# A change to a kernel

A Trainium2 kernel in raw Bass. Each change is traced through the code before it is run; then its result is given, and at the end why.

## The inputs

From the reference program:

~~~python
kernel_name = 'mk_adj_preln_d2_adj_r2_5b7474'
_drawn_inputs = setup_inputs
def setup_inputs(seed: int=0):
    np.random.seed(seed)
    _w = jnp.asarray
    def _rec_inputs():
        import jax
        import jax.numpy as jnp
        _gk = jax.random.key(seed)
        x = -0.000929 + 1 * jax.random.normal(jax.random.fold_in(_gk, 1), (4096, 128), jnp.float32)
        _w = (1.0 + jnp.arange(4096, dtype=jnp.float32)) ** (-0.5)
        _w = _w / _w.mean()
        _pij = jnp.clip(0.000976562 * _w[:, None] * _w[None, :], 0.0, 1.0)
        _a = jax.random.uniform(jax.random.fold_in(_gk, 2), (4096, 4096)) < _pij
        adj = _a.astype(jnp.int32)
        return (x, adj)
    x, adj = _rec_inputs()
    def _L0_gnn_setup():
        import jax, jax.numpy as jnp
        import numpy as np
        NEG_INF = -9000000000000000.0
        ALPHA = 0.2
        key = jax.random.key(seed)
        k1, k2, k3, k4 = jax.random.split(key, 4)
        N, F_IN, H, D = (4096, 128, 4, 32)
        h = jax.random.normal(k1, (N, F_IN), dtype=jnp.float32)
        adj = jax.random.randint(k2, (N, N), 0, 2, dtype=jnp.int32)
        W = jax.random.normal(k3, (F_IN, H * D), dtype=jnp.float32) * (1.0 / np.sqrt(F_IN))
        a = jax.random.normal(k4, (1, H, 2 * D), dtype=jnp.float32)
        return {'h': h, 'adj': adj, 'W': W, 'a': a}
    _L0_gnn_all = _L0_gnn_setup()
    _L0_gnn_in = {k: v for k, v in _L0_gnn_all.items() if k in ('W', 'a')}
    del _L0_gnn_all
    def _L1_gnn_setup():
        import jax, jax.numpy as jnp
        import numpy as np
        from jax import lax
        N = 4096
        D = 128
        CHUNK = 128
        key = jax.random.key(seed)
        k1, k2 = jax.random.split(key)
        x = jax.random.normal(k1, (N, D), dtype=jnp.float32)
        adj = jax.random.randint(k2, (N, N), 0, 2, dtype=jnp.int32)
        return {'x': x, 'adj': adj}
    _L1_gnn_all = _L1_gnn_setup()
    _L1_gnn_in = {k: v for k, v in _L1_gnn_all.items() if k in ()}
    del _L1_gnn_all
    return {'x': x, 'adj': adj, 'L0_gnn_W': _L0_gnn_in['W'], 'L0_gnn_a': _L0_gnn_in['a']}
def setup_inputs(seed=0):
    import zlib
    import numpy as np
    out = dict(_drawn_inputs(seed))
    spreads = {}
    factors = {}
    for name, (base, spread) in spreads.items():
        noise = np.random.default_rng([zlib.crc32(name.encode()), seed]).standard_normal(out[name].shape)
        drawn = base * np.exp(spread * noise) if base else spread * noise
        out[name] = jnp.asarray(drawn.astype(out[name].dtype))
    for name, factor in factors.items():
        out[name] = (out[name] * factor).astype(out[name].dtype)
    return out
~~~

## The kernel

This version passes the check below. Parts that the changes do not touch are left out, as marked.

~~~python
import itertools
from contextlib import ExitStack
import concourse.bass as bass
from concourse import mybir
F32 = mybir.dt.float32
I32 = mybir.dt.int32
I16 = mybir.dt.int16
BF16 = mybir.dt.bfloat16
F16 = mybir.dt.float16
ALU = mybir.AluOpType
ACT = mybir.ActivationFunctionType
AX = mybir.AxisListType.X
# ... lines 13 to 23 left out
def general_path(nc, x, adj, W, a, out):
# ... lines 25 to 33 left out
    with ExitStack() as top:
        def sb(name, shape, dt=F32):
            return top.enter_context(nc.sbuf_tensor(name, shape, dt))
        ps = top.enter_context(nc.psum_tensor("ps", [P, 8, 512], F32))
# ... lines 38 to 310 left out
class Plan:
    def __init__(self, tiles):
        self.batches = edge_batches(tiles)
        self.units = [u for b in self.batches for u in b]
        self.n, self.nb = len(self.units), len(self.batches)
        self.unit0, self.size, self.at, self.block0, self.free_after = [], [], [], [], []
# ... lines 317 to 319 left out
        for k, batch in enumerate(self.batches):
            size = sum(u[5] for u in batch)
            self.unit0.append(un)
# ... lines 323 to 339 left out
        for k, batch in enumerate(self.batches):
# ... lines 341 to 347 left out
        self.batch_of_unit = [k for k, b in enumerate(self.batches) for _ in b]
    def steps(self, k):
        u = self.batches[min(k, self.nb - 1)][0]
        return u[4] - 1 if flat(u) else 0
    def wide(self, k):
        return self.batches[min(k, self.nb - 1)][0][3] + 7 + self.steps(k)
    def third(self, k, heads):
        batch = self.batches[k]
# ... lines 356 to 358 left out
    def tiles(self, k):
        return sorted({u[0] for j in self.whole(k) for u in self.batches[j]})
def edge_path(nc, x, adj, W, a, out, top, missed):
# ... lines 362 to 367 left out
    plan = Plan(T)
    RING = plan.ring
    NV, NB, NBT = plan.n, plan.blocks, plan.nb
# ... lines 371 to 376 left out
    ps = top.enter_context(nc.psum_tensor("psf", [P, 8, 512], F32))
# ... lines 378 to 389 left out
    def edge_attention():
      with ExitStack() as ctx:
# ... lines 392 to 395 left out
        U = max(len(b) for b in plan.batches)
        XW = max(len(b) * (plan.wide(k) + plan.third(k, H)) for k, b in enumerate(plan.batches))
        SK = max(sum(u[5] for u in b) * b[0][3] for b in plan.batches)
        UK = max(len(b) * b[0][3] for b in plan.batches)
# ... lines 400 to 429 left out
        part = sbl("part", [P, max(len(b) * b[0][4] for b in plan.batches)])
# ... lines 431 to 439 left out
        assert max(b[0][3] for b in plan.batches[2:]) <= HALO and SCANNED * H <= P
# ... lines 441 to 449 left out
        wsel = sbl("wsel", [P, max(len(b) * b[0][3] for b in plan.batches if 8 * b[0][4] > b[0][3])])
# ... lines 451 to 458 left out
        ag = sbl("ag", [P, 2, U, D + H])
        den = sbl("den", [P, U, H])
        hp = sbl("hp_f", [P, U, D])
        ex = sbl("ex", [P, U, D])
        dnone = sbl("dnone", [P, U, P], BF16)
        h1b = sbl("h1b", [P, U, D])
        mwh = sbl("mwh", [P, D + H])
        mwh3 = sbl("mwh3", [P, 3, D + H], BF16)
        stats = sbl("stats", [P, 8, 6])
        agg = sbl("agg", [P, T, 2])
        veps = sbl("veps", [P, T])
        rstd = sbl("rstd", [P, T])
        half = sbl("half", [P, T])
        bias = sbl("bias", [P, T])
        wx = OQ[:, 12:14, :].rearrange("p a b -> p (a b)")[:, 0:WX]
        abc = OQ[:, 8:10, :].rearrange("p a b -> p (a b)")
        wa = OQ[:, 10:12, :].rearrange("p a b -> p (a b)").rearrange("p (h s d) -> p h s d", h=H, s=2)
        w_in, x_in = sem("w_in"), [sem(f"x_in{c}") for c in range(4)]
        adj_in = [sem(f"adj_in{b}") for b in range(NA)]
        packed, words_used, words_summed = sem("packed"), sem("words_used"), sem("words_summed")
        consts, pchain, chain = sem("consts"), sem("pchain"), sem("chain")
        packw_ready, wx_ready = sem("packw_ready"), sem("wx_ready")
        var0_ready, rstd0_ready, c0_ready = sem("var0_ready"), sem("rstd0_ready"), sem("c0_ready")
        tr0_done, hT_ready, mm0_done, whx_ready = sem("tr0_done"), sem("hT_ready"), sem("mm0_done"), sem("whx_ready")
        wh_stored, ident_ready, summed, c0_pool = sem("wh_stored"), sem("ident_ready"), sem("summed"), sem("c0_pool")
        mean_done, mean_ready, s_copied = sem("mean_done"), sem("mean_ready"), sem("s_copied")
        mean_split = sem("mean_split")
        x_ready, off_done, r_ready, xb_ready = sem("x_ready"), sem("off_done"), sem("r_ready"), sem("xb_ready")
        mid_ready, near_ready = sem("mid_ready"), sem("near_ready")
        none_ready, dnone_ready = sem("none_ready"), sem("dnone_ready")
        sel_read, sel_done, oqt_done, oq_ready, idx_ready = sem("sel_read"), sem("sel_done"), sem("oqt_done"), sem("oq_ready"), sem("idx_ready")
        gathered = [sem(f"gathered{b}") for b in range(2)]
        e2_ready, rowe_done, max_ready, mback_done = sem("e2_ready"), sem("rowe_done"), sem("max_ready"), sem("mback_done")
        lr_ready, lines_done, ends_ready, mline_ready, mline_done = (sem("lr_ready"), sem("lines_done"), sem("ends_ready"),
                                                                     sem("mline_ready"), sem("mline_done"))
        d_ready, p_ready, g_ready, agg_done = sem("d_ready"), sem("p_ready"), sem("g_ready"), sem("agg_done")
        ag_ready = sem("ag_ready")
        keep_ready, keep_turned, keep_copied, keep_stored, flags_in = (sem("keep_ready"), sem("keep_turned"), sem("keep_copied"),
                                                                       sem("keep_stored"), sem("flags_in"))
        hp_ready, ex_ready, var1_ready, rstd1_ready = sem("hp_ready"), sem("ex_ready"), sem("var1_ready"), sem("rstd1_ready")
        h1_ready, h1_stored = sem("h1_ready"), sem("h1_stored")
        above_mean, last_h1_ready = sem("above_mean"), sem("last_h1_ready")
        block = ctx.enter_context(nc.Block("edges0"))
        oq_n = [0]
        for k in range(NBT):
            oq_n.append(oq_n[-1] + -(-plan.size[k] // 8) + (k >= 2))
        gat_need, tot = [], [0, 0]
        for k in range(NBT):
            tot[k % 2] += 16 * plan.size[k]
            gat_need.append(tot[k % 2])
        NWH = sum(len(tile_rows(wh_table, t, t + 4)) for t in range(0, T, 4))
        POINTS = 4
# ... lines 511 to 517 stand in the diff
                return plan.last[0] + 1
            part = TAKE[k] * (j + 1) // POINTS if k < len(TAKE) and (k or j >= 2) else 0
            tiles = sum(TAKE[:k]) + part
            return plan.last[min(tiles, T - 1)] + 1
        def words_done(k, j):
# ... lines 523 to 529 stand in the diff
            sp.dma_start(abc[:, :], a.rearrange("o h k -> o (h k)").broadcast_to([P, 2 * D])).then_inc(w_in, 16)
            def load_adj(m):
                if m >= NA:
                    sp.wait_ge(packed, (m - NA) // 2 + 1)
                t, c = m // 2, (m % 2) * (N // 2)
                (_, rows), = tile_rows(adj, t, t + 1)
                sp.dma_start(adjt[:, m % NA, :], rows[:, 0, c:c + N // 2]).then_inc(adj_in[m % NA], 16)
            for c in range(4):
                for ts, rows in tile_rows(x, c * T // 4, (c + 1) * T // 4):
                    sp.dma_start(xs[:, ts, :], rows).then_inc(x_in[c], 16)
                if c in (1, 2):
                    load_adj(c - 1)
            for m in range(2, 2 * T):
                load_adj(m)
            sp.wait_ge(packed, T)
            line = keep_table.rearrange("(o n) e -> o (n e)", o=1)
            loads = 0
            for f, (lo, hi) in enumerate(FLAGS):
                sp.wait_ge(keep_copied, f + 1)
                sp.dma_start(keep_table[lo:hi, :], keepT[0:hi - lo, f, :]).then_inc(keep_stored, 16)
                sp.wait_ge(keep_stored, 16 * (f + 1))
                for c in range(lo, hi, 30):
                    d = min(c + 30, hi)
                    sp.dma_start(flags[:, c * P:d * P], line[:, c * P:d * P].broadcast_to([P, (d - c) * P])).then_inc(flags_in, 16)
                    loads += 1
            sp.wait_ge(flags_in, 16 * loads)
        @block.gpsimd
        def _(pool):
            ch = Chain(pool, pchain)
            ch.step(nc.gpsimd.memset(ident[:, :], 0.0))
            nc.gpsimd.affine_select(out=ident[:, :], in_=ident[:, :], compare_op=ALU.not_equal, fill=1.0,
                                    base=0, pattern=[[-1, P]], channel_multiplier=1).then_inc(ident_ready, 1)
            nc.gpsimd.memset(half[:, :], -0.5).then_inc(consts, 1)
            for k in range(BITS):
                nc.gpsimd.memset(maskk[:, k:k + 1], (1 << (9 + k)) + C - 1).then_inc(consts, 1)
            ch.step(nc.gpsimd.iota(cnum[:, :], pattern=[[1, C]], base=0, channel_multiplier=0,
                                   allow_small_or_imprecise_dtypes=True))
            nc.gpsimd.tensor_scalar(cnum[:, :], cnum[:, :], 2.0 ** -12, None, ALU.mult).then_inc(consts, 1)
            nc.gpsimd.memset(ones_b[:, :], 2.0 ** -13).then_inc(consts, 1)
            nc.gpsimd.iota(qpos[:, :], pattern=[[P, MAXB]], base=0, channel_multiplier=1,
                           allow_small_or_imprecise_dtypes=True).then_inc(consts, 1)
            nc.gpsimd.iota(iota[:, :], pattern=[[1, P]], base=1, channel_multiplier=0,
                           allow_small_or_imprecise_dtypes=True).then_inc(consts, 1)
            nc.gpsimd.iota(iota2[:, :], pattern=[[2, MAXB * P]], base=1, channel_multiplier=0,
                           allow_small_or_imprecise_dtypes=True).then_inc(consts, 1)
            nc.gpsimd.iota(slots[:, :], pattern=[[1, 32]], base=0, channel_multiplier=0,
                           allow_small_or_imprecise_dtypes=True).then_inc(consts, 1)
            nc.gpsimd.iota(rown[:, :], pattern=[[0, 1]], base=1, channel_multiplier=1,
                           allow_small_or_imprecise_dtypes=True).then_inc(consts, 1)
            nc.gpsimd.memset(avg[:, :], 1.0 / N).then_inc(consts, 1)
            ch.step(nc.gpsimd.memset(tri[:, :], 1.0))
            ch.step(nc.gpsimd.affine_select(out=tri[:, :], in_=tri[:, :], compare_op=ALU.is_ge, fill=0.0,
# ... lines 582 to 627 left out
        def _(act):
# ... lines 629 to 669 left out
            def distances(k):
                for u in range(len(plan.batches[k])):
                    at, B = plan.off[k][u] * P, plan.batches[k][u][5]
                    act.wait_ge(mid_ready, k + 1)
                    if k:
                        act.wait_ge(r_ready, plan.unit0[k])
# ... lines 676 to 683 left out
                    nc.scalar.copy(OQ[:, plan.at[k] + j:plan.at[k] + j + nb, :],
                                   ps[:, 5 - 2 * ((oq_n[k] + j // 8) % 2), :].bitcast(BF16)[:, 0:nb * P].rearrange("p (b q) -> p b q", q=P)
                                   ).then_inc(oq_ready, 1)
            def stops_out(k):
                if k >= 2:
                    n, R = oq_n[k + 1] - 1, plan.size[k] * H
                    act.wait_ge(oqt_done, n + 1)
                    if k >= 4:
                        act.wait_ge(mline_ready, k - 3)
                    nc.scalar.activation(stops[0:R, k % 2, :].rearrange("p (f c) -> p f c", f=2),
                                         ps[0:R, 5 - 2 * (n % 2), :].bitcast(BF16)[:, 0:6 * P].rearrange("p (f c) -> p f c", f=2)[:, :, P - HALO:2 * P + HALO],
                                         ACT.Copy, scale=-BIG).then_inc(oq_ready, 1)
            def exponentials(k):
                for j in plan.whole(k):
                    act.wait_ge(d_ready, j + 1)
                    bl = slice(plan.at[j], plan.at[j] + plan.size[j])
                    nc.scalar.activation(G[:, bl, D:D + H], dq[:, bl, :], ACT.Exp).then_inc(p_ready, 1)
            def elus(k):
                tl = plan.tiles(k)
                if tl:
                    act.wait_ge(hp_ready, k)
                    nc.scalar.activation(ex[:, 0:len(tl), :], hp[:, 0:len(tl), :], ACT.Exp).then_inc(ex_ready, 1)
            def sums_out(k, part=slice(None)):
                for j, t in list(enumerate(plan.tiles(k)))[part]:
                    act.wait_ge(agg_done, t + 1)
                    if k - 2 >= 1:
                        act.wait_ge(hp_ready, k - 2)
                    nc.scalar.copy(ag[:, k % 2, j, :], ps[:, 6 + t % 2, 0:D + H]).then_inc(ag_ready, 1)
            def h1_out(f):
                tl = plan.tiles(f)
                if tl:
                    act.wait_ge(rstd1_ready, f)
                    if f == NBT - 1:
                        rows_h = E2[:, 0:len(tl) * D].rearrange("p (t d) -> p t d", d=D)
                    else:
                        rows_h = h1b[:, 0:len(tl), :]
                        if f >= 2:
                            act.wait_ge(h1_stored, 16 * (f - 1))
                    for j, t in enumerate(tl):
                        if f == NBT - 1:
                            if j < len(tl) // 2:
                                act.wait_ge(above_mean, j + 1)
                                nc.scalar.activation(rows_h[:, j, :], rows_h[:, j, :], ACT.Copy, scale=rstd[:, t:t + 1]).then_inc(last_h1_ready, 1)
                        else:
                            nc.scalar.activation(rows_h[:, j, :], xs[:, t, :], ACT.Relu, bias=bias[:, t:t + 1],
                                                 scale=rstd[:, t:t + 1]).then_inc(h1_ready, 1)
                    if f == NBT - 1:
                        act.wait_ge(last_h1_ready, len(tl))
                    else:
                        act.wait_ge(h1_ready, tl[-1] + 1)
                    (_, rows), = tile_rows(h1_table, tl[0], tl[-1] + 1)
                    act.dma_start(rows, rows_h).then_inc(h1_stored, 16)
            sum_words_to(words_done(-1, POINTS - 1))
            for k in range(NBT + 1):
                if k in (NBT - 2, NBT):
                    f = (k - NBT + 2) // 2
                    act.wait_ge(keep_turned, f + 1)
                    nb = FLAGS[f][1] - FLAGS[f][0]
                    nc.scalar.copy(keepT[0:nb, f, :], ps[0:nb, 0, :].bitcast(BF16)[:, f * P:(f + 1) * P]).then_inc(keep_copied, 1)
                if k < NBT:
                    distances(k)
                elus(k - 3)
                diagonals(k - 2)
                sum_words_to(words_done(k, 0))
                exponentials(k - 2)
                if k < NBT:
                    one_hots(k)
                sum_words_to(words_done(k, 1))
                if k == 1:
                    act.wait_ge(wh_stored, 16 * NWH)
                    act.wait_ge(mean_done, 1)
                    nc.scalar.copy(mwh[:, 0:D], ps[:, 7, 0:D]).then_inc(mean_ready, 1)
                sum_words_to(words_done(k, 2))
                sums_out(k - 2)
                if k < NBT:
                    stops_out(k)
                sum_words_to(words_done(k, 3))
                if k < NBT:
                    h1_out(k - 3)
            exponentials(NBT - 1)
            diagonals(NBT - 1)
            sums_out(NBT - 1, slice(0, 2))
            elus(NBT - 2)
            sums_out(NBT - 1, slice(2, None))
            h1_out(NBT - 3)
            elus(NBT - 1)
            h1_out(NBT - 2)
            h1_out(NBT - 1)
            act.wait_ge(h1_stored, 16 * (NBT - 1))
        @block.tensor
        def _(pe):
            def pack(t):
                if t >= 2:
                    pe.wait_ge(words_summed, t - 1)
                o = ps[:, t % 2, :]
                for k in range(BITS):
                    m = 2 * t + k // 4
                    if k % 4 == 0:
                        pe.wait_ge(adj_in[m % NA], 16 * (m // NA + 1))
                    bits = adjt[:, m % NA, (k % 4) * C:(k % 4 + 1) * C].bitcast(F16).rearrange("p (c h) -> p c h", h=2)[:, :, 0]
                    nc.tensor.matmul(o, packw[:, k, :], bits, start=(k == 0), stop=False)
                nc.tensor.matmul(o, ones_b[:, :], cnum[:, :], start=False, stop=True).then_inc(packed, 1)
            def means():
                pe.wait_ge(summed, T // 4 - 1)
                for k in range(4):
                    last = nc.tensor.matmul(ps[:, 7, 0:D], avg[:, :], whsum[:, k, :], start=(k == 0), stop=(k == 3))
                last.then_inc(mean_done, 1)
            pe.wait_ge(ident_ready, 1)
            pe.wait_ge(wx_ready, 2)
            for g in range(T // 4 + 1):
# ... lines 794 to 823 left out
            def offsets(k):
                nu, K = len(plan.batches[k]), plan.batches[k][0][3]
# ... lines 826 to 830 left out
            def max_back(k):
# ... lines 832 to 835 left out
                elif plan.whole(k):
                    pe.wait_ge(max_ready, k)
                    nblk = 0
                    for j in plan.whole(k):
                        for u, unit in enumerate(plan.batches[j]):
# ... lines 841 to 846 left out
            def select(k):
# ... lines 848 to 850 left out
                for u, unit in enumerate(plan.batches[k]):
                    pe.wait_ge(r_ready, plan.unit0[k] + u + 1)
# ... lines 853 to 875 left out
            def to_lines(out, tile, S, one):
                flat = lambda b: tile[:, b:b + S, :].rearrange("p b h -> p (b h)")
                for b in range(3):
                    last = nc.tensor.transpose(out[:, b * P:(b + 1) * P], flat(b), one[:, :])
                return last
            def end_lines(k):
                if k >= 2:
                    n, S = oq_n[k + 1] - 1, plan.size[k]
                    pe.wait_ge(ends_ready, k - 1)
                    pe.wait_ge(oq_ready, n - 1)
                    for f in range(2):
                        last = to_lines(ps[0:S * H, 5 - 2 * (n % 2), :].bitcast(BF16)[:, 3 * f * P:3 * (f + 1) * P], ends[:, k % 2, f, :, :],
                                        S, identb)
                    last.then_inc(oqt_done, 1)
            def score_lines(k):
                S = plan.size[k]
                pe.wait_ge(lr_ready, k - 1)
                to_lines(ps[0:S * H, 4, 0:3 * P], ee[:, k % 2, :, :], S, ident).then_inc(lines_done, 1)
            def scores_by_row(j):
                if j >= 2:
                    return score_lines(j)
                Kj = plan.batches[j][0][3]
                pe.wait_ge(e2_ready, j + 1)
                pe.wait_ge(oq_ready, oq_n[j + 1])
                for u, unit in enumerate(plan.batches[j]):
                    for b in range(unit[5]):
                        o = plan.off[j][u] + b
                        last = nc.tensor.matmul(ps[:, 4, u * Kj * H:(u + 1) * Kj * H], OQ[:, plan.at[j] + o, :],
                                                E2[:, o * Kj * H:(o + 1) * Kj * H], start=(b == 0), stop=(b == unit[5] - 1))
                last.then_inc(rowe_done, 1)
            def aggregate(k, part=slice(None)):
                tl = plan.tiles(k)
                if tl:
                    pe.wait_ge(oq_ready, oq_n[k] + -(-plan.size[k] // 8))
                for t in tl[part]:
                    pe.wait_ge(g_ready, t + 1)
                    if t >= 2:
                        pe.wait_ge(ag_ready, t - 1)
                    blocks = [plan.at[j] + plan.off[j][u] + b for j in plan.whole(k)
                              for u, unit in enumerate(plan.batches[j]) if unit[0] == t for b in range(unit[5])]
                    for n, b in enumerate(blocks):
                        nc.tensor.matmul(ps[:, 6 + t % 2, 0:D + H], OQ[:, b, :], G[:, b, 0:D + H], start=(n == 0), stop=False)
                    if t == 0:
                        pe.wait_ge(mean_split, 1)
                    pe.wait_ge(dnone_ready, t + 1)
                    for h in range(3):
                        last = nc.tensor.matmul(ps[:, 6 + t % 2, 0:D + H], dnone[:, t - tl[0], :], mwh3[:, h, :], start=False, stop=(h == 2))
                    last.then_inc(agg_done, 1)
            def turn_flags(f):
                lo, hi = FLAGS[f]
                pe.wait_ge(keep_ready, f + 1)
                pe.wait_ge(words_summed, T - 1)
                nc.tensor.transpose(ps[0:hi - lo, 0, :].bitcast(BF16)[:, f * P:(f + 1) * P], keep[:, lo:hi], identb[:, :]).then_inc(keep_turned, 1)
            for k in range(NBT + 2):
                if k in (NBT - 2, NBT):
                    turn_flags((k - NBT + 2) // 2)
                if k < NBT:
                    offsets(k)
                if k:
                    pack_to(words_free(k - 1, 3))
                if k <= NBT:
                    max_back(k - 2)
                if k < NBT:
                    select(k)
                    turn(k)
                if k == 0:
                    means()
                pack_to(words_free(k, 0))
                pack_to(words_free(k, 1))
                if k == NBT:
                    aggregate(k - 2, slice(0, 3))
                    scores_by_row(k - 1)
                    aggregate(k - 2, slice(3, 5))
                    max_back(k - 1)
                    aggregate(k - 2, slice(5, None))
                else:
                    aggregate(k - 2)
                    if k < NBT:
                        end_lines(k)
                    if 0 <= k - 1 < NBT:
                        scores_by_row(k - 1)
                pack_to(words_free(k, 2))
        @block.vector
        def _(dve):
            ch = Chain(dve, chain)
            step = ch.step
            V = nc.vector
            def mark(ins):
                ch.n += 1
                ins.then_inc(chain, 1)
                return ch.n
            def need(n):
                dve.wait_ge(chain, n)
            def apart(ins):
                n = mark(ins)
                yield
                need(n)
            def together(*stages):
                stages = list(stages)
                while stages:
                    stages = [st for st in stages if next(st, True) is None]
            def spread(ap, n, k):
                return ap.rearrange("p (b o) -> p b o", o=1).broadcast_to([P, n, k])
            dve.wait_ge(ident_ready, 1)
            for k in range(BITS):
                V.tensor_scalar(packw[:, k, :], ident[:, :], float(1 << (8 + k)), None, ALU.mult).then_inc(packw_ready, 1)
            V.tensor_copy(identb[:, :], ident[:, :]).then_inc(packw_ready, 1)
            dve.wait_ge(w_in, 32)
            ab = abc[:, :].rearrange("p (h s d) -> p h s d", h=H, s=2)
            for k in range(2):
                n = mark(V.tensor_tensor(wa[:, :, k, :], ab[:, :, k, :], wx[:, 0:D].rearrange("p (h d) -> p h d", h=H), ALU.mult))
            need(n)
            V.tensor_reduce(wx[:, D:D + H], wa[:, :, 1, :], AX, ALU.add).then_inc(wx_ready, 1)
            V.tensor_reduce(wx[:, D + H:D + 2 * H], wa[:, :, 0, :], AX, ALU.add).then_inc(wx_ready, 1)
            V.memset(mwh[:, D:D + H], 1.0).then_inc(mean_ready, 1)
            V.memset(ee[:, :, :, :], 0.0)
            V.memset(ends[:, :, :, :, :], 0.0)
            for c in range(4):
                dve.wait_ge(x_in[c], 16 * len(tile_rows(x, c * T // 4, (c + 1) * T // 4)))
                ts = range(c * T // 4, (c + 1) * T // 4)
                for t in ts:
                    n = mark(V.bn_stats(stats[:, t % 8, :], xs[:, t, :]))
                need(n)
                for t in ts:
                    n = mark(V.bn_aggr(agg[:, t, :], stats[:, t % 8, :]))
                need(n)
                g = slice(ts[0], ts[-1] + 1)
                V.tensor_scalar(veps[:, g], agg[:, g, 1], EPS, None, ALU.add).then_inc(var0_ready, 1)
                for t in ts[POOL_LN:]:
                    last = V.tensor_scalar(hn[:, t, :], xs[:, t, :], agg[:, t, 0:1], 0.0, ALU.subtract, ALU.max)
                last.then_inc(c0_ready, 1)
            dve.wait_ge(consts, NCONST)
            words_at = {}
            def take_words(k, j):
                for v in range(0 if k < 0 else taken(k, j - 1), taken(k, j)):
                    t, r, F, _, GR, _ = plan.units[v]
                    b = plan.batch_of_unit[v]
                    at = plan.word_at[v]
                    dve.wait_ge(packed, t + 1)
                    words = ps[:, t % 2, :].rearrange("p (m g f) -> p f g m", g=GR, f=F)
                    for g in range(GR):
                        last = V.max(wd[:, at + g * 8:at + g * 8 + 8], words[:, r, g, :])
# ... lines 1018 to 1023 stand in the diff
                wdk = wd[:, plan.word_at[plan.unit0[k]]:][:, 0:nu * 8 * GR].rearrange("p (u w) -> p u w", u=nu)
                dve.wait_ge(words_used, plan.unit0[k] + nu)
                yield
                need(words_at[k])
                steps = plan.steps(k)
                if 8 * GR > K:
                    for q in range(K // 8):
                        for u in range(nu):
                            n = mark(V.max(wsel[:, u * K + 8 * q:u * K + 8 * q + 8], wdk[:, u, :]))
                        if q < K // 8 - 1:
                            for u in range(nu):
                                yield
                                need(n - nu + 1 + u)
                                m = mark(V.match_replace(wdk[:, u, :], wsel[:, u * K + 8 * q:u * K + 8 * q + 8],
                                                         wdk[:, u, :], 0.0))
                            yield
                            need(m)
                    yield
                    need(n)
                    src = wsel[:, 0:nu * K].rearrange("p (u k) -> p u k", u=nu)
                else:
                    src = wdk[:, :, 0:K]
                yield from apart(V.tensor_scalar(wi[:, 0:nu * K].rearrange("p (u k) -> p u k", u=nu), src, 1.0 / WORD, None, ALU.mult))
                cnd = cand[:, 0:nu * K * BITS]
                yield from apart(V.tensor_tensor(cnd.rearrange("p (k b) -> p k b", b=BITS), spread(wi[:, 0:nu * K], nu * K, BITS),
                                     maskk[:, :].rearrange("p (o k) -> p o k", o=1).broadcast_to([P, nu * K, BITS]), ALU.bitwise_and))
                if k >= 2:
                    dve.wait_ge(off_done, k - 1)
                Xk = X[:, k % 2, 0:nu * plan.wide(k)].rearrange("p (u w) -> p u w", u=nu)
                for q in range(K // 8):
                    for u in range(nu):
                        c0, c1 = (u * K * BITS, (u + 1) * K * BITS) if not steps else ((u * K + 8 * q) * BITS, (u * K + 8 * q + 8) * BITS)
                        n = mark(V.max(Xk[:, u, 8 * q:8 * q + 8], cnd[:, c0:c1]))
                    if q < K // 8 - 1 and not steps:
                        for u in range(nu):
                            yield
                            need(n - nu + 1 + u)
                            m = mark(V.match_replace(cnd[:, u * K * BITS:(u + 1) * K * BITS], Xk[:, u, 8 * q:8 * q + 8],
                                                     cnd[:, u * K * BITS:(u + 1) * K * BITS], 0.0))
                        yield
                        need(m)
                yield
                need(n)
                vk = valid[:, k % 3, 0:nu * K].rearrange("p (u k) -> p u k", u=nu)
                yield from apart(V.tensor_scalar(vk, Xk[:, :, 0:K], float(C), None, ALU.is_ge))
                mark(V.tensor_copy(Xk[:, :, K + 2], rown[:, :].broadcast_to([P, nu])))
                if steps:
                    cg = part[:, 0:nu * GR].rearrange("p (u g) -> p u g", u=nu)
                    yield from apart(V.tensor_reduce(cg, vk.rearrange("p u (g m) -> p u g m", m=8), AX, ALU.add))
                    mark(V.tensor_scalar(Xk[:, :, K + 3], cg[:, :, 0], -1.0, 8.0, ALU.mult, ALU.add))
                    V.tensor_reduce(Xk[:, :, K + 1], cg, AX, ALU.add).then_inc(x_ready, 1)
                else:
                    V.tensor_reduce(Xk[:, :, K + 1], vk, AX, ALU.add).then_inc(x_ready, 1)
            def rows_of_edges(k):
                batch = plan.batches[k]
# ... lines 1079 to 1086 left out
                if k:
                    dve.wait_ge(near_ready, plan.unit0[k])
# ... lines 1089 to 1112 left out
                for us in ([range(nu)] if nu < 3 else [range(0, nu // 2), range(nu // 2, nu)]):
# ... lines 1114 to 1116 left out
                    dve.wait_ge(near_ready, plan.unit0[k] + us[-1] + 1)
                    V.tensor_scalar(Rm[:, plan.at[k] + B0:plan.at[k] + B1, :].rearrange("p b q -> p (b q)"), near[:, B0 * P:B1 * P], 1.0, None,
                                    ALU.is_lt).then_inc(r_ready, len(us))
            def edges(k):
                batch = plan.batches[k]
# ... lines 1122 to 1177 left out
            def scores(k):
                K, S = plan.batches[k][0][3], plan.size[k]
# ... lines 1180 to 1192 left out
            def maxima(k):
# ... lines 1194 to 1207 left out
                batch = plan.batches[k]
# ... lines 1209 to 1249 left out
            def weigh(k):
                for j in plan.whole(k):
                    dve.wait_ge(p_ready, j + 1)
                    for u, unit in enumerate(plan.batches[j]):
# ... lines 1254 to 1258 left out
                        if k > 1 or (j == 1 and u == len(plan.batches[1]) - 1):
# ... lines 1260 to 1264 left out
                nt = hi - lo
                g = slice(tl[lo], tl[hi - 1] + 1)
                sums_k, hp_k = ag[:, k % 2, lo:hi, :], hp[:, lo:hi, :]
                dve.wait_ge(ag_ready, tl[hi - 1] + 1)
                yield from apart(V.reciprocal(den[:, lo:hi, :], sums_k[:, :, D:D + H]))
                scaled = V.tensor_tensor(hp_k.rearrange("p t (h d) -> p t h d", h=H),
                                         sums_k[:, :, 0:D].rearrange("p t (h d) -> p t h d", h=H),
                                         den[:, lo:hi, :].rearrange("p t (h o) -> p t h o", o=1).broadcast_to([P, nt, H, HD]),
                                         ALU.mult)
                if hi == len(tl):
                    scaled.then_inc(hp_ready, 1)
                    dve.wait_ge(hp_ready, k)
                else:
                    yield from apart(scaled)
                yield from apart(V.scalar_tensor_tensor(out=xs[:, g, :].rearrange("p t d -> p (t d)"), in0=hp_k.rearrange("p t d -> p (t d)"), scalar=0.0,
                                                        in1=xs[:, g, :].rearrange("p t d -> p (t d)"), op0=ALU.max, op1=ALU.add))
            def finish_rest(k):
                tl = plan.tiles(k)
                nt = len(tl)
                g = slice(tl[0], tl[-1] + 1)
                dve.wait_ge(ex_ready, k)
                line = lambda ap: ap.rearrange("p t d -> p (t d)")
                yield from apart(V.scalar_tensor_tensor(out=line(xs[:, g, :]), in0=line(ex[:, 0:nt, :]), scalar=1.0,
                                                        in1=line(xs[:, g, :]), op0=ALU.min, op1=ALU.add))
                for t in tl:
                    n = mark(V.bn_stats(stats[:, t % 8, :], xs[:, t, :]))
                yield
                need(n)
                for t in tl:
                    n = mark(V.bn_aggr(agg[:, t, :], stats[:, t % 8, :]))
                yield
                need(n)
                V.tensor_scalar(veps[:, g], agg[:, g, 1], EPS, None, ALU.add).then_inc(var1_ready, 1)
                V.tensor_scalar(bias[:, g], agg[:, g, 0], -1.0, None, ALU.mult).then_inc(var1_ready, 1)
            def split_scores():
                dve.wait_ge(whx_ready, T)
                s_all = whx[:, :, D + H:D + 2 * H]
                E3 = E2[:, 0:T * H].rearrange("p (t h) -> p t h", h=H)
                step(V.tensor_copy(s3[:, 0, :, :], s_all))
                step(V.tensor_tensor(E3, s_all, s3[:, 0, :, :], ALU.subtract))
                step(V.tensor_copy(s3[:, 1, :, :], E3))
                V.tensor_tensor(s3[:, 2, :, :], E3, s3[:, 1, :, :], ALU.subtract).then_inc(s_copied, 1)
                dve.wait_ge(s_copied, 1)
            def split_mean():
                dve.wait_ge(mean_ready, 2)
                step(V.tensor_copy(mwh3[:, 0, :], mwh[:, :]))
                step(V.tensor_tensor(mwh[:, :], mwh[:, :], mwh3[:, 0, :], ALU.subtract))
                step(V.tensor_copy(mwh3[:, 1, :], mwh[:, :]))
                V.tensor_tensor(mwh3[:, 2, :], mwh[:, :], mwh3[:, 1, :], ALU.subtract).then_inc(mean_split, 1)
            def when(there, stage, k):
                return [stage(k)] if there else []
# ... lines 1316 to 1322 stand in the diff
                        together(finish(k - 3, 0, 3))
                    together(*when(k - 2 < NBT, less_max, k - 2))
                    together(*when(k - 2 < NBT, weigh, k - 2))
                    together(finish(k - 3, 3 if k == NBT + 1 else 0))
                    together(finish_rest(k - 3))
                    continue
                together(*when(plan.tiles(k - 3), finish, k - 3))
                if k == 0:
                    split_scores()
                together(*when(new, rows_of_edges, k), *when(0 <= k - 2 < NBT, distances_to_max, k - 2))
                take_words(k, 0)
                together(*when(plan.tiles(k - 3), finish_rest, k - 3))
                take_words(k, 1)
                if k == 2:
                    split_mean()
                together(*when(plan.whole(k - 2), weigh, k - 2))
                together(*when(new, edges, k))
                if 2 <= k < NBT:
                    line_ends(k)
# ... lines 1342 to 1350 stand in the diff
                V.tensor_scalar(last_h1[:, j, :], xs[:, t, :], agg[:, t, 0:1], 0.0, ALU.subtract, ALU.max).then_inc(above_mean, 1)
            dve.wait_ge(above_mean, len(tl))
            dve.wait_ge(rstd1_ready, NBT - 1)
            for j, t in enumerate(tl[len(tl) // 2:], len(tl) // 2):
                V.tensor_scalar(last_h1[:, j, :], last_h1[:, j, :], rstd[:, t:t + 1], None, ALU.mult).then_inc(last_h1_ready, 1)
            dve.wait_ge(words_summed, T)
            n = mark(V.tensor_scalar(none[:, :], sums[:, :], 2.0 ** 24 * WORD, None, ALU.is_ge))
            m = mark(V.tensor_scalar(sums[:, :], sums[:, :], 1.0 / (C * WORD), -(C - 1) / 2.0, ALU.mult, ALU.add))
            mark(V.tensor_reduce(totals[:, 1:2], high[:, :], AX, ALU.add))
            need(n)
            mark(V.tensor_reduce(totals[:, 2:3], none[:, :], AX, ALU.add))
            need(m)
            n = mark(V.tensor_reduce(totals[:, 0:1], sums[:, :], AX, ALU.add))
            need(n)
            step(V.tensor_scalar(totals[:, 1:2], totals[:, 1:2], 1.0 / C, None, ALU.mult))
            step(V.tensor_copy(missed[:, 0:3], totals[:, 0:3]))
            step(V.tensor_scalar(last_q[:, :], meta[:, :, 1], -1.0, None, ALU.add))
            step(V.tensor_tensor(last_q[:, :], last_q[:, :], kq[:, :], ALU.is_equal))
    def edge_max():
      with ExitStack() as ctx:
        def sbl(name, shape, dt=F32):
            return ctx.enter_context(nc.sbuf_tensor(name, shape, dt))
        def sem(name):
            return ctx.enter_context(nc.semaphore(name))
        Q = 4
        NG = 6
        NEAR = 3
        BACK = (3, 4, 7)
        SIZES = [Q] * ((NB - 6) // Q) + [Q // 2] * ((NB - 2 - (NB - 6) // Q * Q) // 2)
        SIZES += [1] * (NB - sum(SIZES))
        GROUPS = [(sum(SIZES[:g]), w) for g, w in enumerate(SIZES)]
        assert sum(SIZES) == NB and max(SIZES) == Q and NEAR <= NG
        GROUP_OF = [g for g, w in enumerate(SIZES) for _ in range(w)]
        rows_out = sbl("rows_out", [P, T, D])
        G1 = sbl("G1", [P, NG, Q, P])
        onesf = sbl("onesf", [P, P])
        S = sbl("S", [P, 3, Q * P])
        Sb = sbl("Sb", [P, 3, Q * P])
        OL = sbl("OL", [P, 3, Q, P])
        pl = sbl("pl", [P, 1, P])
        found = [sem(f"g1_in{b}") for b in range(NG)]
        ones_ready, tr_done = sem("ones_ready"), sem("tr_done")
        scan_done, back_done, sb_ready, ol_ready, pool_done, pool_used, out_ready, stored, miss_done, mchain = (
            sem("scan_done"), sem("back_done"), sem("sb_ready"), sem("ol_ready"), sem("pool_done"), sem("pool_used"),
            sem("out_ready"), sem("stored"), sem("miss_done"), sem("mchain"))
        block = ctx.enter_context(nc.Block("edges1"))
        LASTB = {plan.unit_block0[i] + plan.units[i][5] - 1: i for i in range(NV)}
        FIRSTB = {plan.unit_block0[i]: i for i in range(NV)}
        ENDS = sorted(set(LASTB) | {n0 + w - 1 for n0, w in GROUPS})
        ends_to = lambda m: ENDS.index(m) + 1
        UNIT_OF = [max(v for v in range(NV) if plan.unit_block0[v] <= m) for m in range(NB)]
# ... lines 1402 to 1540 left out
~~~

## The check

Each version is built for the chip and then run in the instruction-level simulator with its race detector on. The run must end, and the outputs must be finite and agree with the reference within bounds. A version can fail by a data race, a semaphore race, a deadlock, NaN or inf, wrong values, a read of memory that it has not written, or a refusal by the build. The simulator fills memory that was never written with NaN and refuses most reads of bytes that still belong to an earlier tile.

## Change 1, to the kernel above

~~~diff
--- before.py
+++ after.py
@@ -511,7 +511,7 @@
         FLAGS = [(0, plan.block0[NBT - 2]), (plan.block0[NBT - 2], NB)]
         POOL_LN = T // 8 - 1
         NCONST = 1 + BITS + 8 + 1
-        TAKE = [3, 4, 4, 4, 4, 4, 4, 4]
+        TAKE = [3, 3, 3, 3, 3, 4, 4, 4]
         TAKE += [T - 1 - sum(TAKE)]
         def taken(k, j):
             if k < 0:
@@ -523,7 +523,7 @@
             return max([t for t in range(T) if plan.last[t] < taken(k, j)], default=-1)
         def words_free(k, j):
             return min(words_done(k, j) + 2, T - 1)
-        assert all(taken(k, POINTS - 2) >= plan.unit0[k + 1] + len(plan.batches[k + 1]) for k in range(NBT - 1))
+        assert all(taken(k, POINTS - 1) >= plan.unit0[k + 1] + len(plan.batches[k + 1]) for k in range(NBT - 1))
         @block.sync
         def _(sp):
             sp.dma_start(wx[:, 0:D], W).then_inc(w_in, 16)
@@ -1018,6 +1018,10 @@
                         if g < GR - 1:
                             words_at[b] = mark(last)
                     last.then_inc(words_used, 1)
+            def words(k, *points):
+                for j in points:
+                    take_words(k, j)
+                    yield
             def extract(k):
                 batch = plan.batches[k]
                 nu, K, GR = len(batch), batch[0][3], batch[0][4]
@@ -1316,7 +1320,8 @@
             take_words(-1, POINTS - 1)
             for k in range(NBT + 3):
                 new = k < NBT
-                together(*when(new, extract, k))
+                if k == 0:
+                    together(extract(0))
                 if k > NBT:
                     together(*when(k - 2 < NBT, maxima, k - 2))
                     if k == NBT + 1:
@@ -1342,9 +1347,11 @@
                 if k in (NBT - 3, NBT - 1):
                     lo, hi = FLAGS[0 if k == NBT - 3 else 1]
                     V.tensor_scalar(keep[:, lo:hi], kq[:, lo:hi], 0.0, None, ALU.is_gt).then_inc(keep_ready, 1)
-                take_words(k, 2)
                 together(*when(0 <= k - 1 < NBT, scores, k - 1))
-                take_words(k, 3)
+                early = k + 1 < NBT and taken(k, 1) >= plan.unit0[k + 1] + len(plan.batches[k + 1])
+                together(words(k, 2, 3), *when(early, extract, k + 1))
+                if not early:
+                    together(*when(k + 1 < NBT, extract, k + 1))
             tl = plan.tiles(NBT - 1)
             last_h1 = E2[:, 0:len(tl) * D].rearrange("p (t d) -> p t d", d=D)
             for j, t in enumerate(tl):
~~~

### Trace

1. The diff, hunk by hunk.
   - `TAKE` changes from `[3,4,4,4,4,4,4,4]` to `[3,3,3,3,3,4,4,4]`. The appended ninth entry is `T - 1 - sum(TAKE)`. It touches `taken`, `words_done` and `words_free`, and so PSUM banks 0 and 1 through `pack(t)`, plus semaphores `packed`, `words_used` and `words_summed`.
   - The assert compares `taken(k, POINTS - 1)` instead of `POINTS - 2`.
   - A new generator `words(k, *points)` calls `take_words` and yields.
   - `extract(k)` leaves the head of the vector loop; only `extract(0)` stays.
   - `take_words(k, 2)` moves behind `scores(k - 1)`. `extract(k + 1)` runs at the end of trip k, interleaved when `early`, otherwise behind points 2 and 3. It touches `wd`, `wsel`, `wi`, `cand`, `X`, `valid`, `part`, `x_ready` and `off_done`.

2. The numbers. N = 4096 and P = 128, so T = 32. Old sum: 3 + 28 = 31, ninth entry 0. New sum: 15 + 12 = 27, ninth entry 4. `taken` ends in `plan.last[min(tiles, T - 1)] + 1` with `tiles = sum(TAKE[:k]) + part`, so `words_done(k, j)` is the number `tiles`. New values at j = 3: k=0: 3; 1: 6; 2: 9; 3: 12; 4: 15; 5: 19; 6: 23; 7: 27; 8: 31. Old values: 3, 7, 11, 15, 19, 23, 27, 31, with nothing left for k = 8. Taking now finishes one trip later.

3. Does the assert bound `NBT`? At k = NBT-2 it demands all `n` units, so 31 tiles. The old form at j = 2 gives 30 at k = 7 and 31 at k = 8, hence NBT >= 10 in the passing kernel. The new form gives 27 at k = 7 and 31 at k = 8, again NBT >= 10. With j = 2 the new list would give 30 at k = 8, so the relaxed assert is what NBT = 10 would require. `edge_batches` is left out, so NBT itself is not printed.

4. An estimate of NBT from the inputs. The mean degree is about 4 and falls as the inverse square root of the row, so tile 0 holds about 22 blocks of 128 edges, tile 1 about 10, and the last tiles about 3 each. The code treats tile 0 as spread over batches 0 and 1 (`j == 1 and u == len(plan.batches[1]) - 1`). Late batches hold more than five tiles (`slice(5, None)`) or about that. Thirty-one further tiles in eight batches growing from two or three to five or six fit the take schedule closely. NBT = 10 is the likeliest value, but not proved.

5. Is `extract(k + 1)` safe on its buffers? It writes `X[:, (k+1) % 2]` after `off_done >= k`, which is `offsets(k - 1)` finished, the last Tensor user of that half. Tensor issues that in its trip k-1, so the wait can be met. `valid[:, (k+1) % 3]` is the slot of batch k-2, whose vector stages `distances_to_max` and `weigh` stand earlier in trip k. The single buffers `wi`, `cand`, `wsel` and `part` are used by vector code in program order behind `need` waits; readers in left-out lines cannot be checked.

6. Does `extract` see its words? With `early`, `taken(k, 1)` already covers batch k+1, so `words_at[k + 1]` exists before `need(words_at[k])` and `words_used` was incremented. Without it, `together(words(k, 2, 3))` drains first and the assert covers the batch. For k = 0, `take_words(-1, 3)` stands before. Interleaved marks only raise `chain` in the vector queue's order, so `need(n)` keeps its meaning.

7. Does moving `take_words(k, 2)` behind `scores(k - 1)` close a cycle? Scalar runs `sum_words_to(words_done(k, 2))` before `sums_out(k - 2)`. Tensor's `aggregate(k - 2)` waits for `ag_ready` from there, and `scores_by_row(k - 1)` follows it. One way to a cycle would be for `scores(k - 1)` to wait for `scores_by_row(k - 1)`. But `scores_by_row` waits on `lr_ready` or `e2_ready`, which name outputs of the score stage, so the dependence appears to go the other way. The body of `scores` is left out; nothing printed closes a cycle here.

8. Who else relies on when words finish? Tensor's `turn_flags(f)` writes bank 0 and has `pe.wait_ge(words_summed, T - 1)`, that is 31. It is first called with f = 0 at the head of tensor trip `k = NBT - 2`, ahead of `offsets(k)` and `pack_to(words_free(k - 1, 3))`. `pack(t)` waits `words_summed >= t - 1`, that is tiles 0 to t-2 summed, so the count is one per tile. The value 31 needs tiles 0 to 30 packed and summed.

9. Old schedule at NBT = 10: the last packing before trip 8 is `pack_to(words_free(7, 2))`. `words_done(7, 2)` = 27 + 3 = 30, plus 2 is capped at 31, so every tile is already packed. Vector takes through tile 31 at (7, 3), scalar sums them at (7, 3), and the wait is met.

10. New schedule at NBT = 10: `sum(TAKE[:7])` = 23 and the part at j = 2 is 4*3//4 = 3, so `words_done(7, 2)` = 26 and `words_free(7, 2)` = 28. Tensor enters trip 8 with tiles 0 to 28 packed, 29 tiles, then stops in `turn_flags(0)` for 31. Tiles 29 to 31 are packed only by later instructions of the same tensor queue: `words_free(7, 3)` = 29, `words_free(8, 0)` = 30, `words_free(8, 1)` = 31. The Trainium skill (PSUM page) says matmuls start and complete in program order, and the wait stands in front of them. Vector and scalar can bring `words_summed` to 28 at most after (7, 3). Nothing else prints a route to 31.

11. Would another NBT avoid it? At NBT = 11 the wait comes at trip 9, after `words_free(8, 2)` = min(30 + 2, 31) = 31, and it is met. So the stop hinges on NBT = 10, which steps 3 and 4 favour: the list and the relaxed assert finish exactly at k = 8 = NBT - 2.

12. Weighing. Buffers, chain counts and word availability hold on the printed lines. The fault met first is the tensor queue waiting in `turn_flags(0)` for sums of tiles that the same queue has not packed. With ten batches it occurs on every schedule. The forecast is a hang, with the doubt resting on the unprinted batch count.

Verdict before the run: it deadlocks (chance of passing: 23 in 100).

### Result

The version deadlocked.

~~~text
DeadlockException: Deadlock detected!
simulate(): machine quiescent with 10 timeline(s) still parked — deadlock:
  Core 0: PE waits for ACT, ACT waits for PE.
  The program has branches, so an instruction said to be still to come may never run.
  Core 0: PE is stuck at I-2550 (Matmult, kernel.py:928): words_summed (Sem113) is 28 and must be >= 31. ACT I-1175 (Activation, kernel.py:631) would add 1, but comes 21 instructions after I-1145, where ACT is stuck; 3 more instructions would add to it.
  Core 0: ACT is stuck at I-1145 (TensorCopy, kernel.py:742): keep_turned (Sem164) is 0 and must be >= 1. PE I-2550 (Matmult, kernel.py:928) would add 1, but PE is stuck at it; 1 more instruction would add to it.
  Core 0: SP is stuck at I-182 (EventSemaphore, just before kernel.py:549): packed (Sem111) is 29 and must be >= 32. PE I-2565 (Matmult, kernel.py:785) would add 1, but comes 12 instructions after I-2550, where PE is stuck; 2 more instructions would add to it.
  Core 0: PL is stuck at I-625 (RegisterMove, just before kernel.py:624): off_done (Sem135) is 8 and must be >= 9. PE I-2553 (Matmult, kernel.py:830) would add 1, but comes 2 instructions after I-2550, where PE is stuck; 1 more ins
~~~

## Trying a fix

Steps 8 to 10 found it: PE waits in `turn_flags(0)` with `words_summed` at 28 of 31; SP's `packed` at 29 confirms tiles 0 to 28. The new `TAKE` finishes in trip 8, so the flag turn and its copy must follow that trip, preserving `TAKE`.

~~~diff
--- before.py
+++ after.py
@@ -736,6 +736,6 @@
             sum_words_to(words_done(-1, POINTS - 1))
             for k in range(NBT + 1):
-                if k in (NBT - 2, NBT):
-                    f = (k - NBT + 2) // 2
+                if k in (NBT - 1, NBT):
+                    f = k - NBT + 1
                     act.wait_ge(keep_turned, f + 1)
                     nb = FLAGS[f][1] - FLAGS[f][0]
@@ -928,6 +928,6 @@
                 nc.tensor.transpose(ps[0:hi - lo, 0, :].bitcast(BF16)[:, f * P:(f + 1) * P], keep[:, lo:hi], identb[:, :]).then_inc(keep_turned, 1)
             for k in range(NBT + 2):
-                if k in (NBT - 2, NBT):
-                    turn_flags((k - NBT + 2) // 2)
+                if k in (NBT - 1, NBT):
+                    turn_flags(k - NBT + 1)
                 if k < NBT:
                     offsets(k)
~~~

Before trip 9, `words_free(8, 1)` is 31 and scalar's `words_done(8, 2)` is 30, which brings `words_summed` to 31 before either queue reaches the moved lines. Bank 0 receives no later pack, and the two flag ranges use disjoint columns. Trips through 7 already ran the new word order. Left-out Pool lines and the last batches, never reached by the failed run, could still hide a race or another wait. Chance of passing: 82 in 100.

The patched version passed the check.

The pass confirms both hunks together, not either alone; the patched version was not run on a chip. It cures the cycle and keeps the whole change, giving up a trip of lead for the first flag turn and copy.

The try's "must follow that trip" is too strong even with `TAKE` kept: the wait needs tiles 0 to 30 packed before it in the tensor queue, which `pack_to(words_free(8, 0))` does, and their sums ahead of ACT's wait on `keep_turned`. The printed lines do not rule out a place inside trip 8 behind that work; none was run. The forecast's "before either queue reaches" fits ACT and PE. No other printed place needs mending.

## Why change 1 failed

The rule comes from the code: a wait on `words_summed` in `turn_flags` needs its tiles packed earlier in the same tensor queue. Before the change, `words_free(7, 2)` = 31 and the sums of trip 7 protected it. On a chip the same waits are unsatisfiable; the Trainium skill (Debugging Trainium Hangs) lists that as a kernel hang. Not run there.

The trace in hindsight. The forecast was right, and steps 8 to 10 decided it. Step 4's batch count was an estimate, since `edge_batches` is left out; the message's `off_done` of 8 at the head of trip `NBT - 2` settles NBT = 10. Step 10 left ACT's wait on `keep_turned` unmentioned, though the message shows it as the other side of the cycle. Steps 5 and 7 rested partly on left-out lines; the patched version keeps the moved `extract` and `take_words` and passes, so the check found no fault there. The case of eleven batches in step 11 is not run.

To carry over. When a schedule table that spreads work over trips is stretched, recount every wait at a fixed trip on a count of that work, on each queue that also produces it, against what has been issued before that trip.
